# A change to a kernel

A Trainium2 kernel in raw Bass. Each change is traced through the code before it is run; then its result is given, and at the end why.

## The inputs

From the reference program:

~~~python
kernel_name = 'mk_early_fusion_embed_d2_tok_img768_r4_c01d93'
~~~

The reference program's inputs, by name, type and shape:

~~~text
x: float32 [16, 3, 112, 112]
x_txt: int32 [16, 77]
mask_BS_i1_0: int32 [16, 77]
L0_tok_W: float32 [192, 3840]
L0_tok_b: float32 [192]
L0_tok_gamma: float32 [192]
L0_tok_beta: float32 [192]
L0_txt_word_emb: float32 [30522, 192]
L0_txt_pos_emb: float32 [128, 192]
L0_txt_type_emb: float32 [2, 192]
L0_txt_ln_gamma: float32 [192]
L0_txt_ln_beta: float32 [192]
L0_attn_proj: float32 [64, 16]
L0_attn_ln1_g: float32 [192]
L0_attn_ln1_b: float32 [192]
L0_attn_ln2_g: float32 [192]
L0_attn_ln2_b: float32 [192]
L0_attn_W1: float32 [192, 768]
L0_attn_b1: float32 [768]
L0_attn_W2: float32 [768, 192]
L0_attn_b2: float32 [192]
L0_ffn_enc_w: float32 [192, 64]
L0_ffn_enc_b: float32 [64]
L0_ffn_sw_w: float32 [64, 8]
L0_ffn_sw_b: float32 [8]
L0_ffn_w1: float32 [8, 192, 64]
L0_ffn_b1: float32 [8, 64]
L0_ffn_w2: float32 [8, 64, 192]
L0_ffn_b2: float32 [8, 192]
L1_attn_W_q: float32 [192, 192]
L1_attn_W_k: float32 [192, 192]
L1_attn_W_v: float32 [192, 192]
L1_attn_W_o: float32 [192, 192]
L1_ffn_frac: float32 [2, 256]
L1_ffn_Wq: float32 [192, 192]
L1_ffn_bq: float32 [192]
L1_ffn_Wk: float32 [192, 192]
L1_ffn_bk: float32 [192]
L1_ffn_Wv: float32 [192, 192]
L1_ffn_bv: float32 [192]
L1_ffn_Wo: float32 [192, 192]
L1_ffn_bo: float32 [192]
L1_ffn_gamma: float32 []
L1_ffn_ln1_g: float32 [192]
L1_ffn_ln1_b: float32 [192]
L1_ffn_ln2_g: float32 [192]
L1_ffn_ln2_b: float32 [192]
L1_ffn_Wg: float32 [4, 192]
L1_ffn_bg: float32 [4]
L1_ffn_W1: float32 [4, 192, 768]
L1_ffn_b1: float32 [4, 768]
L1_ffn_W2: float32 [4, 768, 192]
L1_ffn_b2: float32 [4, 192]
~~~

## The kernel

This version passes the check below. Parts that the changes do not touch are left out, as marked.

~~~python
from contextlib import ExitStack
import concourse.bass as bass
from concourse import mybir
F32 = mybir.dt.float32
BF16 = mybir.dt.bfloat16
I32 = mybir.dt.int32
ALU = mybir.AluOpType
ACT = mybir.ActivationFunctionType
AX = mybir.AxisListType
B = 16
TI = 49
TT = 77
T = TI + TT
D = 192
KC = 96
# ... lines 16 to 27 left out
F = 768
FC = F // 128
HK = 64
NH = D // HK
FP = FC // 2
G = 4
GT = G * T
NG = B // G
# ... lines 36 to 38 left out
E1 = 4
# ... lines 40 to 42 left out
TB = D - TA
# ... lines 44 to 47 left out
def program(nc, p1, tokw, tok_b, ids, types, word_emb, type_emb, rows_in, text_in, eps_in, vecs, favor_in, f_w1, f_b1, f_w2,
            enc_w, sw_w, x_w1, x_b1, x_w2, x_b2, a_w, g_w, gate_w, gate_bias, m_w1, m_b1, m_w2, m_b2, gamma,
            rope, ident_in, centre_in, same_in, causal_in, expand_in, iota_in, out):
    with ExitStack() as ctx:
# ... lines 52 to 55 left out
        bank = ctx.enter_context(nc.psum_tensor("bank", [128, 8, 512], F32))
# ... lines 57 to 74 left out
        xhid = fbuf[:, 0:C0 * GT].rearrange("p (f t) -> p f t", f=C0)
        xsn = fbuf[0:T, C0 * GT:C0 * GT + G * D].rearrange("p (t d) -> p t d", t=G)
# ... lines 77 to 82 left out
        w_f1 = sb("w_f1", [128, NH, FP, 128])
        w_fb1 = sb("w_fb1", [128, FC])
        w_f2 = sb("w_f2", [128, FC, D])
# ... lines 86 to 93 left out
        w_gate = sb("w_gate", [128, NH, E1])
        gate_b = sb("gate_b", [T, E1])
        w_mb1 = sb("w_mb1", [128, E1, FC])
        w_mb2 = sb("w_mb2", [E1, D])
        w_m1 = sb("w_m1", [128, E1, NH, FP, 128])
        w_m2 = sb("w_m2", [128, E1, FC, D])
# ... lines 100 to 111 left out
        hid = work[:, 0:FC * GT].rearrange("p (f t) -> p f t", f=FC)
        acc = work[0:T, FC * GT:FC * GT + G * D].rearrange("p (t d) -> p t d", t=G)
        twice = work[0:T, FC * GT + G * D:FC * GT + 3 * G * D].rearrange("p (t c r d) -> p t c r d", t=G, c=NH, r=2)
        xt3 = sb("xt3", [128, NH, GT])
        pairs = fbuf[0:T, 0:2 * G * D].rearrange("p (t c r d) -> p t c r d", t=G, c=NH, r=2)
# ... lines 117 to 163 left out
        enct = sb("enct", [R0 + 1, GT])
# ... lines 165 to 171 left out
        oht = sb("oht", [E0, GT])
        ohtb = sb("ohtb", [E0, GT], BF16)
# ... lines 174 to 176 left out
        def S(name):
            if name not in sems:
                sems[name] = sem(name)
            return sems[name]
        early = [(ident[:], ident_in[0]), (w_f[:], favor_in), (rowtab[:], rows_in), (typerows[:], type_emb.partition_broadcast(T)),
                 (types_sb[:], types), (tokb[:], tok_b), (textrow[:], text_in), (epsrow[:], eps_in)]
        weights = [(w_f1[:], f_w1), (w_fb1[:], f_b1),
                   (w_f2[:], f_w2), (w_enc[:], enc_w), (w_sw[:], sw_w), (w_x1[:], x_w1), (w_xb1[:], x_b1),
                   (w_x2[:], x_w2), (w_xb2[:], x_b2), (iota8[:], iota_in), (w_a[:], a_w), (ropes[:], rope),
                   (centre[:], centre_in), (same[:], same_in), (w_g[:], g_w), (gamma_sb[:], gamma.partition_broadcast(T)),
                   (w_gate[:], gate_w), (gate_b[:], gate_bias.partition_broadcast(T)), (w_mb1[:], m_b1), (w_mb2[:], m_b2)]
        late = [(w_m1[:], m_w1), (w_m2[:], m_w2)]
        NW = len(weights)
        block = ctx.enter_context(nc.Block())
        @block.sync
        def _(sp):
            sp.dma_start(ids_sb[:], ids).then_inc(S("ids_in"), 16)
            for u in range(PF // 2):
                cs = slice(2 * u, 2 * u + 2)
                sp.dma_start(tokw_sb[:, cs], tokw[:, cs]).then_inc(S(f"tok_in{u}"), 16)
                sp.dma_start(grids[:, 0, cs], p1[0, :, cs].rearrange("p c (n y x) -> p c n y x", n=G, y=8)).then_inc(S(f"tok_in{u}"), 16)
            sp.dma_start(grids[:, 1], p1[1].rearrange("p c (n y x) -> p c n y x", n=G, y=8)).then_inc(S("p1_in1"), 16)
            sp.dma_start(vec[:], vecs.partition_broadcast(T)).then_inc(S("vec_in"), 16)
            for k in range(2, NG):
                sp.wait_ge(S("tok_mm"), k - 1)
                sp.dma_start(grids[:, k % 2], p1[k].rearrange("p c (n y x) -> p c n y x", n=G, y=8)).then_inc(S("p1_in1" if k % 2 else "tok_in0"), 16)
                if k == 2:
                    for dst, src in weights:
                        sp.dma_start(dst, src).then_inc(S("weights_in"), 16)
            for dst, src in late:
                sp.dma_start(dst, src).then_inc(S("late_in"), 16)
            for b, n in ((0, G), (G, G), (2 * G, G), (3 * G, 2), (3 * G + 2, 2)):
                sp.wait_ge(S("final"), b + n)
                sp.dma_start(out[b:b + n].rearrange("b t d -> t b d"), stream[:, b:b + n, :]).then_inc(S("out_done"), 16)
            sp.wait_ge(S("out_done"), 16 * (NG + 1))
        def hidden_bank(k, c):
            return (6, 3 if k == NG - 1 else 7)[c % 2]
        def mask_bank(k, c):
# ... lines 215 to 220 stand in the diff
            return not isinstance(k, int) or 0 <= k < B
        @block.gpsimd
        def _(pool):
            nc.gpsimd.memset(ones[:], 1.0).then_inc(S("pool_const"), 1)
            nc.gpsimd.memset(feps[:], 1e-4).then_inc(S("pool_const"), 1)
            nc.gpsimd.memset(halves[:, 0, :], -0.5).then_inc(S("pool_const"), 1)
            nc.gpsimd.memset(halves[:, 1, :], 0.5).then_inc(S("pool_const"), 1)
            nc.gpsimd.memset(xpad[:], 0.0).then_inc(S("pool_const"), 1)
            pool.wait_ge(S("pool_const"), 5)
            nc.gpsimd.memset(xpad[:, :, :, ONE:ONE + 1], 1.0).then_inc(S("pool_const"), 1)
            nc.gpsimd.memset(qp[:, :, :, :, T:TQ], 1e-4).then_inc(S("pool_const"), 1)
            pool.wait_ge(S("ids_in"), 16)
            for b in range(B):
                pool.indirect_dma_start(stream[TI:T, b, :], None, word_emb, bass.IndirectOffsetOnAxis(ids_sb[:, b:b + 1], 0)).then_inc(S(f"words_in{b // G}"), 16)
            pool.dma_start(identb[:], ident_in[0]).then_inc(S("cast_in"), 16)
            pool.dma_start(causal[:], causal_in).then_inc(S("cast_in"), 16)
            pool.dma_start(expand[:], expand_in).then_inc(S("cast_in"), 16)
            pool.wait_ge(S("pool_const"), 7)
            rs = [0]
            def inverse_deviation(P, n, lo=0):
                rs[0] += 1
                pool.wait_ge(S("var_ready"), rs[0])
                nc.gpsimd.tensor_tensor(rstd[0:P, lo:lo + n], var[0:P, lo:lo + n], halves[0:P, 0, 0:n], ALU.pow).then_inc(S("rstd_ready"), 1)
            def attention_tokens(n, k):
                if n == "a":
                    if inside(k - G):
                        pool.wait_ge(S("a_xtmm"), k - G + 1)
                    dst = xs[:, k % G, :]
                else:
                    dst = x1[:, k, :]
                nc.gpsimd.tensor_scalar(dst, stream[:, k, :], mean[:, k:k + 1], rstd[:, k:k + 1],
                                        ALU.subtract, ALU.mult).then_inc(S(n + "_xs"), 1)
            def causal_slot(s):
                if inside(s + 5):
                    attention_tokens("a", s + 5)
                if inside(s):
                    probs = prt[:, s % 2].rearrange("p j (c t) -> p (j c) t", t=T)
# ... lines 258 to 357 left out
        def _(dve):
# ... lines 359 to 432 left out
            def finished_moments(x, k, eps, dst):
                rows, mean_, var_, msum_, mdif_ = (group(x[part], k % NG) for part in ("st", "mean", "var", "msum", "mdif"))
                nc.vector.tensor_tensor(msum_, rows[:, :, 1], rows[:, :, 4], ALU.add)
                nc.vector.tensor_tensor(mdif_, rows[:, :, 1], rows[:, :, 4], ALU.subtract)
                done(nc.vector.tensor_tensor(var_, rows[:, :, 2], rows[:, :, 5], ALU.add))
# ... lines 438 to 441 left out
            def text_sums(k):
                rows = slice(0, T)
                words = stream[rows, G * k:G * k + G, :]
                dve.wait_ge(S(f"words_in{k}"), 16 * G)
                done(nc.vector.tensor_tensor(words, words, rowtab[rows, 0, :].unsqueeze(1).to_broadcast([T, G, D]), ALU.add))
                for b in range(G * k, G * k + G):
                    ins = nc.vector.scalar_tensor_tensor(stream[rows, b, :], typerows[rows, 1, :], typef[rows, b:b + 1], stream[rows, b, :],
# ... lines 449 to 535 left out
            def doubled(shift, r, dst=twice):
                nc.vector.tensor_tensor(dst[:, :, :, r, :], xs[:].rearrange("p t (c d) -> p t c d", d=HK),
                                        vec[:, shift, :].rearrange("p (c d) -> p c d", d=HK).unsqueeze(1).to_broadcast([T, G, NH, HK]),
# ... lines 539 to 650 left out
            def take_routes(k):
                dve.wait_ge(S("x_oht"), k + 1)
                nc.vector.tensor_copy(oht[:], bank[0:E0, 0, 0:GT])
                nc.vector.tensor_copy(ohtb[:], bank[0:E0, 0, 0:GT]).then_inc(S("x_ohts"), 1)
            def masked(k, c):
                dve.wait_ge(S("x_hid"), C0 * k + c + 1)
                dve.wait_ge(S("x_mask"), C0 * k + c + 1)
                nc.vector.tensor_tensor(xhid[:, c, :], xhid[:, c, :], bank[:, mask_bank(k, c), 0:GT], ALU.mult).then_inc(S("x_masked"), 1)
# ... lines 659 to 793 left out
                    attended("g", s - 1)
                if inside(s + 1):
                    scaled_queries(s + 1)
                if inside(s + 3):
                    keys(s + 3)
                if inside(s + 2):
                    variances(s + 2)
                if inside(s - 2):
                    count_attended("g", s - 2)
            ready = []
            for s in range(FILL, B + 2 + LEAD):
                causal_slot(s)
                if s >= G + 1 and (s - 1) % G == 0 and inside(s - G - 1):
                    stats[0] += G
                    deviations(T, G, 1e-5, s - G - 1)
                q = s - LEAD
                standard_slot(q)
                if q in (5, 9, 13, 17):
                    stats[0] += G
                    ready.append(deviations(T, G, 1e-5, q - 5))
                if q == 9:
                    mixture_rows(0)
                if q in (10, 11):
                    mixture_pairs(0, q - 10)
            dve.wait_ge(S("g_sum"), B)
            def expert_sums(g, e, ts=range(G)):
                for t in ts:
                    dve.wait_ge(S("n_y"), 2 * NG + 16 * g + (4 * e + (t | 1) + 1))
                    if e == 2:
                        dve.wait_ge(S("m_bsum"), 4 * g + (t + 1))
                    elif e > 0:
                        dve.wait_ge(S("m_acc"), 16 * g + (4 * e + t - 3))
                    start = pairs[:, t, :, 0, :] if e == 0 else acc[:, t, :].rearrange("p (c d) -> p c d", d=HK)
                    y = bank[0:T, 4 + t // 2, t % 2 * D:(t % 2 + 1) * D]
                    nc.vector.scalar_tensor_tensor(acc[:, t, :].rearrange("p (c d) -> p c d", d=HK), y.rearrange("p (c d) -> p c d", d=HK),
                                                   pe_[:, t, E1 + e:E1 + e + 1], start, ALU.mult, ALU.add).then_inc(S("m_acc"), 1)
            def mixture_slot(g):
                dve.wait_ge(S("m_logits"), g + 1)
                raw = lg[:, :, E1:2 * E1]
                done(nc.vector.tensor_tensor(raw.rearrange("p (r h) e -> p h r e", h=2),
                                             bank[0:T, 0:2, 0:2 * E1].rearrange("p h (r e) -> p h r e", e=E1),
                                             gate_b[:].unsqueeze(1).unsqueeze(1).to_broadcast([T, 2, 2, E1]), ALU.add))
                softmax(E1, raw, "m", g + 1)
                p4, o1, o2 = pe_[:, :, 0:E1], onehot[:, :, 0:E1], one2[:, :, 0:E1]
                done(first_of(o1, p4, 2))
                done(nc.vector.scalar_tensor_tensor(lg[:, :, 0:E1], o1, -2.0, p4, ALU.mult, ALU.add))
                done(first_of(o2, lg[:, :, 0:E1], 2))
                done(nc.vector.tensor_tensor(o1, o1, o2, ALU.add))
                nc.vector.tensor_tensor(pe_[:, :, E1:2 * E1], o1, p4, ALU.mult).then_inc(S("m_comb"), 1)
                dve.wait_ge(S("m_comb"), g + 1)
                expert_sums(g, 0)
                dve.wait_ge(S("m_combt"), g + 1)
                nc.vector.tensor_copy(oht[0:E1, :], bank[0:E1, 0, 0:GT]).then_inc(S("m_combts"), 1)
                expert_sums(g, 1)
                for t in range(G):
                    dve.wait_ge(S("m_b"), g + 1)
                    dve.wait_ge(S("m_acc"), 16 * g + (4 + t + 1))
                    nc.vector.tensor_tensor(acc[:, t, :], acc[:, t, :], bank[0:T, t // 2, t % 2 * D:(t % 2 + 1) * D], ALU.add).then_inc(S("m_bsum"), 1)
                if g + 1 < NG:
                    mixture_rows(g + 1)
                    mixture_pairs(g + 1, 0)
                    mixture_pairs(g + 1, 1)
                expert_sums(g, 2)
                if g < NG - 1:
                    expert_sums(g, 3)
                    final_moments(g, range(G))
                    final_rows(g, range(G), g + 1)
                else:
                    for p in range(2):
                        expert_sums(g, 3, range(2 * p, 2 * p + 2))
                        final_moments(g, range(2 * p, 2 * p + 2))
                    for p in range(2):
                        final_rows(g, range(2 * p, 2 * p + 2), g + 1 + p)
                dve.wait_ge(S("final"), G * g + G)
            def final_moments(g, ts):
                dve.wait_ge(S("m_acc"), 16 * g + 12 + ts[-1] + 1)
                for t in ts:
                    ins = nc.vector.bn_stats(st[:, t, :], acc[:, t, :])
                done(ins)
                moments(T, len(ts), 1e-5, done, ts[0]).then_inc(S("m_var"), 1)
            def final_rows(g, ts, n):
# ... lines 875 to 884 left out
        def _(act):
# ... lines 886 to 890 left out
            def take_images(k):
# ... lines 892 to 894 left out
                nc.scalar.activation(tokt[:, 0:G * TI], bank[:, 5 if k == 1 else 4, 0:G * TI], ACT.Identity, bias=tokb[:, 0:1]).then_inc(S("tok_sb"), 1)
                nc.scalar.activation(tokt[:, G * TI:G * TI * 3 // 2], bank[:, 5 if k == 1 else 4, G * TI:G * TI * 3 // 2], ACT.Identity,
                                     bias=tokb[:, 1:2]).then_inc(S("tok_sb"), 1)
            def raw_norms(k):
                act.wait_ge(S("raw_ready"), k + 1)
                for b in range(G * k, G * k + G):
                    nc.scalar.activation(stream[:, b, :], stream[:, b, :], ACT.Identity, bias=raw["back"][:, b:b + 1],
                                         scale=raw["rstd"][:, b:b + 1]).then_inc(S("raw_norm"), 1)
            def first_norm(b):
                act.wait_ge(S("emb_ready"), b // G + 1)
                nc.scalar.activation(x1[:, b, :], stream[:, b, :], ACT.Identity, bias=emb["back"][:, b:b + 1],
                                     scale=emb["rstd"][:, b:b + 1]).then_inc(S("f_x1"), 1)
            def second_norm(k):
# ... lines 908 to 910 left out
                nc.scalar.activation(fx[:, k % 2, :], stream[:, k, :], ACT.Identity, bias=back2[:, k:k + 1],
                                     scale=scale2[:, k:k + 1]).then_inc(S("f_xs"), 1)
            def gelu_tokens(g, t):
                act.wait_ge(S("n_xtmm"), G * g + t + 1)
                nc.scalar.copy(xt3[:, :, t * T:(t + 1) * T], bank[:, t % 2 if g else 4, 0:NH * T].rearrange("p (c t) -> p c t", c=NH)).then_inc(S("n_xt"), 1)
            def gelu_pair(g, p):
                act.wait_ge(S("n_hmm"), FP * g + p + 1)
                for h in range(2):
                    f = 2 * p + h
                    nc.scalar.activation(hid[:, f, :], bank[:, 2 + h, 0:GT], ACT.Gelu, bias=w_fb1[:, f:f + 1]).then_inc(S("n_hid"), 1)
            def kernel_slot(s):
                if inside(s + 4):
                    second_norm(s + 4)
                if inside(s + 1):
# ... lines 925 to 927 left out
                    nc.scalar.activation(ek[:, (s + 1) % 2], ek[:, (s + 1) % 2], ACT.Identity, bias=feps[0:T, 0:1]).then_inc(S("f_ek"), 1)
# ... lines 929 to 957 left out
            def doubled_tokens(g, ts=range(G)):
                for t in ts:
                    act.wait_ge(S("n_xtmm"), B + G * g + t + 1)
                    nc.scalar.copy(xt3[:, :, t * T:(t + 1) * T], bank[:, mixture_bank(g, t), 0:NH * T].rearrange("p (c t) -> p c t", c=NH)).then_inc(S("n_xt"), 1)
            def route_tokens(k):
                act.wait_ge(S("x_xtmm"), k + 1)
                nc.scalar.copy(xtg[0:KC, :, :], bank[0:KC, 0:2, 0:GT]).then_inc(S("x_xt"), 1)
            def encoded(k):
                act.wait_ge(S("x_encmm"), k + 1)
                nc.scalar.copy(enct[0:R0, :], bank[0:R0, 0, 0:GT]).then_inc(S("x_enc"), 1)
# ... lines 968 to 970 left out
            def routed_hidden(k, c):
                act.wait_ge(S("x_hmm"), C0 * k + c + 1)
                nc.scalar.activation(xhid[:, c, :], bank[:, hidden_bank(k, c), 0:GT], ACT.Gelu, bias=w_xb1[:, c:c + 1]).then_inc(S("x_hid"), 1)
# ... lines 974 to 1021 left out
            def take_attended(n, k):
                act.wait_ge(S(n + "_otmm"), k + 1)
                nc.scalar.copy(ot[0:KC, 0, :, :], bank[0:KC, 6, 0:NK * T].rearrange("p (c t) -> p c t", c=NK)).then_inc(S(n + "_ot"), 1)
            def causal_slot(s):
                if inside(s + 2):
                    take_heads("a", s + 2)
                if inside(s + 3):
                    act.wait_ge(S("a_vmm"), s + 4)
                    nc.scalar.copy(vpad[:, (s + 3) % VB, :, 0:HD], bank[0:T, 4, 256:256 + D].rearrange("p (h d) -> p h d", d=HD)).then_inc(S("a_v"), 1)
                if inside(s + 4):
                    act.wait_ge(S("a_xtmm"), s + 5)
                    nc.scalar.copy(xt[0:KC, s % 2, :, :], bank[0:KC, 4, 0:NK * T].rearrange("p (c t) -> p c t", c=NK)).then_inc(S("a_xt"), 1)
                if inside(s - 1):
                    take_output("a", s - 1)
                if inside(s):
                    exponentials("a", s)
                if inside(s + 1):
                    take_shifted("a", s + 1)
                if inside(s - 1):
                    take_attended("a", s - 1)
            def standard_slot(s):
                if inside(s + 2):
                    take_heads("g", s + 2)
                if inside(s - 1):
                    take_output("g", s - 1)
                if inside(s + 4):
                    act.wait_ge(S("g_xtmm"), s + 5)
                    nc.scalar.copy(xtc[:, s % 2].rearrange("p a c t -> p (a c t)"), bank[0:KC + 1, 4, 0:2 * NK * T]).then_inc(S("g_xt"), 1)
                if inside(s):
                    exponentials("g", s)
                if inside(s - 1):
                    take_attended("g", s - 1)
                if inside(s + 3):
                    act.wait_ge(S("g_qvmm"), s + 4)
                    nc.scalar.copy(pads[:, s % 3, 0, :, 0:HD], bank[0:T, 4, 0:D].rearrange("p (h d) -> p h d", d=HD)).then_inc(S("g_qv"), 1)
                    nc.scalar.copy(vpad[:, (s + 4) % VB, :, 0:HD], bank[0:T, 4, D:2 * D].rearrange("p (h d) -> p h d", d=HD)).then_inc(S("g_qv"), 1)
                if inside(s + 1):
                    take_shifted("g", s + 1)
# ... lines 1060 to 1066 stand in the diff
                network_slot(s)
            for s in range(FILL, B + 2 + LEAD):
# ... lines 1069 to 1085 stand in the diff
            for g in range(NG):
                mixture_slot(g)
        @block.tensor
        def _(pe):
            mm = nc.tensor.matmul
            def image_product(k, w, grid, part, dy, dx, first, last):
                if part == 0:
                    return mm(bank[:, 5 if k == 1 else 4, 0:G * TI], w[:, 0:TA], grid[:, :, dy:dy + 7, dx:dx + 7], start=first, stop=last,
                              skip_group_check=True)
                for q in range(2):
                    ins = mm(bank[TB * q:TB * q + TB, 5 if k == 1 else 4, G * TI:G * TI * 3 // 2], w[:, TA:D],
                             grid[:, 2 * q:2 * q + 2, dy:dy + 7, dx:dx + 7], start=first, stop=last, skip_group_check=True)
                return ins
            def image_products(k, lo, hi):
                taps = ((1, 1), (1, 0), (0, 1), (0, 0))
                for n in range(lo, hi):
                    part, c, shift = n // (PF * SHIFTS), (n % (PF * SHIFTS)) // SHIFTS, n % SHIFTS
                    if n == 0:
                        if k > 1:
                            pe.wait_ge(S("tok_sb"), 2)
                        if k > 2:
                            pe.wait_ge(S("tok_in"), 2 * k)
                        pe.wait_ge(S("p1_in1" if k % 2 else "tok_in0"), 16 * ((k + 1) // 2) if k % 2 else 48)
                    dy, dx = taps[shift]
                    ins = image_product(k, tokw_sb[:, c, 1 + shift, :], grids[:, k % 2, c], part, dy, dx, n % (PF * SHIFTS) == 0,
                                        n % (PF * SHIFTS) == PF * SHIFTS - 1)
                if hi == 2 * PF * SHIFTS:
                    ins.then_inc(S("tok_mm"), 1)
            def first_image_products():
                taps = ((1, 1), (1, 0), (0, 1), (0, 0))
                for u in range(PF // 2):
                    pe.wait_ge(S(f"tok_in{u}"), 32)
                    pe.wait_ge(S("tokw_ready"), (3, 5, 8)[u])
                    for c in (2 * u, 2 * u + 1):
                        for part in range(2):
                            for shift in range(SHIFTS):
                                dy, dx = taps[shift]
                                ins = image_product(0, tokw_sb[:, c, 1 + shift, :], grids[:, 0, c], part, dy, dx, c == 0 and shift == 0 and part == 0,
                                                    c == PF - 1 and shift == SHIFTS - 1)
                ins.then_inc(S("tok_mm"), 1)
            def images_back(k, p):
# ... lines 1127 to 1130 left out
                for i in range(2):
                    n = 2 * p + i
                    nc.tensor.transpose(back[:, i * D:i * D + TA], tokt[:, n * TI:(n + 1) * TI], ident[:])
                    rows = slice(TB * p, TB * p + TB)
                    ins = nc.tensor.transpose(back[:, i * D + TA:(i + 1) * D], tokt[rows, (G + i) * TI:(G + i + 1) * TI], ident[rows, rows])
# ... lines 1136 to 1156 left out
            def token_features(x, which, first, name):
                for c in range(NQ):
                    for j in range(2):
                        ins = mm(bank[0:T, first + j, c * 2 * M:(c + 1) * 2 * M], x[halves_of(j), c * T:(c + 1) * T], w_f[halves_of(j), which, :],
# ... lines 1161 to 1173 left out
            def kernel_slot(s):
# ... lines 1175 to 1182 left out
                if inside(s):
# ... lines 1184 to 1186 left out
                    for c in range(NQ):
                        for j in range(2):
                            n = 2 * c + j
                            ins = mm(bank[:, 3, n * 2 * PAD:(n + 1) * 2 * PAD], ek[:, s % 2, j, c * 2 * M:(c + 1) * 2 * M],
# ... lines 1191 to 1193 left out
                if inside(s + 2):
                    pe.wait_ge(S("f_kd"), s + 3)
                    mm(bank[0:T, 0, 384:384 + HEADS], ones[:], kdiag[:], start=True, stop=True).then_inc(S("f_kb"), 1)
                if inside(s + 1):
                    pe.wait_ge(S("f_ekexp"), s + 2)
                    for c in range(NQ):
                        for j in range(2):
                            ins = mm(bank[:, 1 + j, c * T:(c + 1) * T], w_f[halves_of(j), 1, :], xsh[halves_of(j), c * T:(c + 1) * T],
# ... lines 1202 to 1209 left out
                if inside(s):
# ... lines 1211 to 1214 left out
                    for c in range(NQ):
                        for j in range(2):
                            ins = mm(bank[HK * j:HK * j + HK, 7, c * TQ:(c + 1) * TQ], cb[:, 2 * c + j, :], qp[:, s % 2, j, c, :],
# ... lines 1218 to 1234 left out
            def gelu_tokens(g, t):
                pe.wait_ge(S("n_xs"), 2 * g + 2)
                if g == 0 and t > 0:
                    pe.wait_ge(S("n_xt"), t)
                elif t >= 2:
                    pe.wait_ge(S("n_xt"), G * g + t - 1)
                for c in range(NH):
# ... lines 1242 to 1247 left out
            def gelu_hidden(g, p):
                pe.wait_ge(S("n_xt"), G * g + G)
                pe.wait_ge(S("n_hid"), FC * g + 2 * p)
                if p < 2 and g > 1:
                    pe.wait_ge(S("x_masked"), C0 * (g - 1))
                for c in range(NH):
                    for h in range(2):
                        ins = mm(bank[:, 2 + h, 0:GT], w_f1[halves_of(h), c, p, :], xt3[halves_of(h), c, :], start=(c == 0), stop=(c == NH - 1))
                ins.then_inc(S("n_hmm"), 1)
            def gelu_outputs(g, pair):
                if g > 1:
                    pe.wait_ge(S("x_sum"), G * (g - 1))
                for i in range(2):
                    t = 2 * pair + i
                    for f in range(FC):
                        if t == 0:
                            pe.wait_ge(S("n_hid"), FC * g + f + 1)
                        ins = mm(bank[0:T, 4 + pair, i * D:(i + 1) * D], hid[:, f, t * T:(t + 1) * T], w_f2[:, f, :],
                                 start=(f == 0), stop=(f == FC - 1))
                ins.then_inc(S("n_y"), 1)
            def route_tokens(k):
                pe.wait_ge(S("x_xs"), k + 1)
                for c in range(NK):
                    for t in range(G):
                        ins = nc.tensor.transpose(bank[0:KC, c, t * T:(t + 1) * T], xsn[:, t, c * KC:(c + 1) * KC], ident[0:T, 0:T])
                ins.then_inc(S("x_xtmm"), 1)
            def doubled_tokens(g, ts):
                pe.wait_ge(S("n_xs"), 2 * (NG + g) + 2)
                for t in ts:
                    if t >= 2:
                        pe.wait_ge(S("n_xt"), B + G * g + t - 1)
                    for c in range(NH):
                        ins = nc.tensor.transpose(bank[:, mixture_bank(g, t), c * T:(c + 1) * T], pairs[:, t, c, :, :].rearrange("p r d -> p (r d)"), ident[0:T, 0:T])
                    ins.then_inc(S("n_xtmm"), 1)
            def gates(g):
                pe.wait_ge(S("n_xt"), B + G * g + G)
                for r in range(G // 2):
                    for c in range(NH):
                        for h in range(2):
                            rows = slice(HK * h, HK * h + HK)
                            t = 2 * r + h
                            ins = mm(bank[0:T, h, r * E1:(r + 1) * E1], xt3[rows, c, t * T:(t + 1) * T], w_gate[rows, c, :],
                                     start=(c == 0), stop=(c == NH - 1))
                ins.then_inc(S("m_logits"), 1)
            def hidden_pair(w, p, pair):
                pe.wait_ge(S("n_hid"), FC * NG + 2 * max(pair - 1, 0))
# ... lines 1294 to 1300 stand in the diff
                    if t == 0:
                        pe.wait_ge(S("n_hid"), FC * NG + chunks + f + 1)
                    ins = mm(bank[0:T, 4 + t // 2, t % 2 * D:(t % 2 + 1) * D], hid[:, f, t * T:(t + 1) * T], w[:, f, :], start=(f == 0), stop=(f == FC - 1))
                ins.then_inc(S("n_y"), 1)
            def encode(k):
                pe.wait_ge(S("x_xt"), k + 1)
                pe.wait_ge(S("tail_ready"), 1)
                for c in range(NK):
                    kc = KC + (c == NK - 1)
                    ins = mm(bank[0:R0, 0, 0:GT], w_enc[0:kc, c, :], xtg[0:kc, c, :], start=(c == 0), stop=(c == NK - 1))
                ins.then_inc(S("x_encmm"), 1)
            def logits(k):
                pe.wait_ge(S("x_enc"), k + 1)
                for t in range(G):
                    ins = mm(bank[0:T, 1, t * E0:(t + 1) * E0], enct[:, t * T:(t + 1) * T], w_sw[:], start=True, stop=True)
                ins.then_inc(S("x_logits"), 1)
            def routes(k):
                pe.wait_ge(S("x_onehot"), k + 1)
                for t in range(G):
                    ins = nc.tensor.transpose(bank[0:E0, 0, t * T:(t + 1) * T], onehot[:, t, :], ident[0:T, 0:T])
                ins.then_inc(S("x_oht"), 1)
            def routed_hidden(k, c):
                if c == 0:
                    pe.wait_ge(S("f_at"), B)
                    pe.wait_ge(S("x_ohts"), k + 1)
                    if k == NG - 1:
                        pe.wait_ge(S("x_masked"), C0 * k)
                if c >= 2:
                    pe.wait_ge(S("x_hid"), C0 * k + c - 1)
                    pe.wait_ge(S("x_masked"), C0 * k + c - 1)
                for h in range(NK):
                    ins = mm(bank[:, hidden_bank(k, c), 0:GT], w_x1[:, h, c * 128:(c + 1) * 128], xtg[0:KC, h, :], start=(h == 0), stop=(h == NK - 1))
                ins.then_inc(S("x_hmm"), 1)
                if c < 2 and k + 1 < NG:
                    pe.wait_ge(S("n_hid"), FC * (k + 2))
                mm(bank[:, mask_bank(k, c), 0:GT], expand[:, c * 128:(c + 1) * 128], ohtb[:], start=True, stop=True).then_inc(S("x_mask"), 1)
            def routed_outputs(k, ts=range(G)):
                if k + 1 < NG and ts[0] == 0:
                    pe.wait_ge(S("n_sum"), 2 * (k + 1) + 2)
                for t in ts:
                    y = bank[0:T, out_bank(k, t), t % 2 * D:(t % 2 + 1) * D]
                    for c in range(C0):
                        if t == 0:
                            pe.wait_ge(S("x_masked"), C0 * k + c + 1)
                        mm(y, xhid[:, c, t * T:(t + 1) * T], w_x2[:, c, :], start=(c == 0), stop=False)
                    ins = mm(y, oht[:, t * T:(t + 1) * T], w_xb2[:], start=False, stop=True)
# ... lines 1347 to 1400 left out
            def scores(n, k):
# ... lines 1402 to 1404 left out
                if n == "a":
                    if k == 0:
                        pe.wait_ge(S("x_sum"), B)
                    for j in range(QB):
                        mm(bank[0:T, j, 0:SB], identb[0:T, 0:T], causal[:], start=True, stop=False, skip_group_check=True)
                for c in range(NQ):
                    cols = slice(c * T, c * T + T)
                    for j in range(QB):
                        ins = mm(bank[0:T, j, cols], qkt[strip(j), k % 3, 0, cols], qkt[strip(j), k % 3, 1, cols],
                                 start=(n == "g"), stop=True, skip_group_check=True)
                ins.then_inc(S(n + "_s"), 1)
            def shifted_scores(n, k):
# ... lines 1417 to 1419 left out
                for c in range(NQ):
                    cols = slice(c * T, c * T + T)
                    for j in range(QB):
                        ins = mm(bank[0:T, j, cols], qkt[strip1(j), k % 3, 1, cols], qpt[strip1(j), cols], start=True, stop=True)
# ... lines 1424 to 1445 left out
            def values(n, k):
# ... lines 1447 to 1451 left out
                for c in range(NQ):
                    cols = slice(c * T, c * T + T)
                    for j in range(QB):
                        ins = mm(bank[PAD * j:PAD * j + PAD, 6, cols], vpad[:, (k + (n == "g")) % VB, QB * c + j, :], prt[:, k % 2, j, cols],
# ... lines 1456 to 1467 left out
            def output_projection(n, w, k):
                pe.wait_ge(S(n + "_ot"), k + 1)
                for c in range(NK):
                    kc = KC + (c == NK - 1 and n == "g")
                    ins = mm(bank[0:T, 6, 256:256 + D], ot[0:kc, 0, c, :], w[0:kc, c, 3 * D:4 * D], start=(c == 0), stop=(c == NK - 1))
                ins.then_inc(S(n + "_o"), 1)
            def project(out_, tokens, w, rows, col, width):
                for c in range(NK):
                    ins = mm(out_, tokens[0:rows, c, :], w[0:rows, c, col:col + width], start=(c == 0), stop=(c == NK - 1))
# ... lines 1477 to 1496 left out
                if inside(s):
                    shifted_scores("a", s)
                if inside(s - 1):
                    output_back("a", s - 1)
                if inside(s + 3):
                    pe.wait_ge(S("a_v"), s + 4)
                    if inside(s + 4):
                        pe.wait_ge(S("a_xt"), s + 5)
                    project(bank[0:T, 4, 0:2 * D], xt[:, (s + 3) % 2], w_a, KC, 0, 2 * D).then_inc(S("a_qkmm"), 1)
                if inside(s + 1):
                    shifted_queries("a", s + 1)
                if inside(s - 1):
                    attended_transposes("a", s - 1)
            def centred_products(k):
                pe.wait_ge(S("g_k"), k + 1)
                pe.wait_ge(S("g_qv"), 2 * k + 2)
                for c in range(NQ):
                    keys = pads[:, k % 3, 1, QB * c:QB * c + QB, :]
                    ins = mm(bank[:, 4, c * QB * HD:(c + 1) * QB * HD], keys.rearrange("p h d -> p (h d)"), keys[:, :, 0:HD],
                             start=True, stop=True)
                ins.then_inc(S("g_c"), 1)
            def query_forms(k):
                pe.wait_ge(S("g_cb"), k + 1)
                pe.wait_ge(S("g_qkt"), k + 1)
                for c in range(NQ):
                    ins = mm(bank[0:T, 7, 256 + c * QB * HD:256 + (c + 1) * QB * HD], qkt[:, k % 3, 0, c * T:(c + 1) * T], cbd[:, c, :],
                             start=True, stop=True)
                ins.then_inc(S("g_cq"), 1)
            def centred_tokens(k):
                pe.wait_ge(S("g_xs"), k + 1)
                if inside(k - 2):
                    pe.wait_ge(S("g_cb"), k - 1)
                if inside(k - 1):
                    pe.wait_ge(S("g_xt"), k)
                rows = KC + 1
                for c in range(NK):
                    nc.tensor.transpose(bank[0:rows, 4, c * T:(c + 1) * T], x1w[:, k, c * KC:c * KC + rows], ident[0:T, 0:T])
# ... lines 1534 to 1540 stand in the diff
                    centred_products(s + 2)
                if inside(s - 2):
                    output_projection("g", w_g, s - 2)
                if inside(s + 2):
                    head_transposes("g", s + 2)
                if inside(s - 1):
                    values("g", s - 1)
                if inside(s + 4):
                    centred_tokens(s + 4)
                if inside(s):
                    shifted_scores("g", s)
                if inside(s - 1):
                    output_back("g", s - 1)
                if inside(s + 3):
                    pe.wait_ge(S("g_xt"), s + 4)
# ... lines 1556 to 1561 stand in the diff
                    query_forms(s + 2)
                if inside(s + 3):
                    if inside(s + 4):
                        pe.wait_ge(S("g_xt"), s + 5)
                    elif inside(s + 2):
                        pe.wait_ge(S("g_cb"), s + 3)
                    project(bank[0:T, 4, 0:2 * D], xtc[:, (s + 3) % 2, 0], w_g, KC + 1, 0, 2 * D).then_inc(S("g_qvmm"), 1)
                if inside(s + 1):
                    shifted_queries("g", s + 1)
            pe.wait_ge(S("weights_in"), 16 * NW)
            for s in range(NG + 1):
                network_slot(s)
            pe.wait_ge(S("tail_ready"), 2)
            for s in range(FILL, B + 2 + LEAD):
# ... lines 1576 to 1599 stand in the diff
                        pe.wait_ge(S("m_bsum"), G * g + G)
                        doubled_tokens(g + 1, (0, 1))
                    for t in range(G):
                        if t % 2 == 0 and E1 * g + e > 0:
                            pe.wait_ge(S("m_acc"), G * (E1 * g + e - 1) + t + 2)
                        outputs(w_m2[:, e], t, FC * (E1 * g + e))
                        if t == 1 and e == E1 - 1 and g + 1 < NG:
                            doubled_tokens(g + 1, (2, 3))
                    if e == 1:
                        pe.wait_ge(S("m_combts"), g + 1)
                        for t in range(G):
                            ins = mm(bank[0:T, t // 2, t % 2 * D:(t % 2 + 1) * D], oht[0:E1, t * T:(t + 1) * T], w_mb2[:], start=True, stop=True)
                        ins.then_inc(S("m_b"), 1)
            for g in range(NG):
                mixture_slot(g)
def kernel(**inputs):
    import numpy as np
    import concourse.bacc as bacc
    from concourse.bass_utils import run_bass_kernel_spmd
    a = {k: np.asarray(x) for k, x in inputs.items()}
    nc = bacc.Bacc("TRN2", target_bir_lowering=False, num_devices=1)
    half = 8
    def quadrant_rows(w):
        n = w.shape[0]
        w = w.reshape(n, 2, half, 2, half, 3).transpose(0, 1, 3, 2, 4, 5)
        return w.reshape(n, 2, 2, half * half * 3)
    x = a["x"].reshape(B, 3, 14, half, 14, half)
    blocks = np.arange(-1, 15) % 14
    x = x[:, :, blocks][:, :, :, :, blocks]
    x = x.reshape(B, 3, 8, 2, half, 8, 2, half).transpose(3, 6, 4, 7, 1, 0, 2, 5)
    p1 = x.reshape(PF, 128, NG, G, 8, 8).transpose(2, 1, 0, 3, 4, 5).reshape(NG, 128, PF, G * 64)
    wt = quadrant_rows(a["L0_tok_W"].reshape(D * 5, 16, 16, 3)).reshape(D, 5, 2, 2, D)
    wt = np.stack([wt[:, 0, ::-1, ::-1]] + [wt[:, k] for k in range(1, 5)])
    tokw = wt.reshape(5, D, PF, 128).transpose(3, 2, 0, 1)
    def chunks(w, k=KC):
        return w.reshape(w.shape[0] // k, k, w.shape[1]).transpose(1, 0, 2)
    def paired(w):
        n = w.shape[1] // 256
        return w.reshape(NH, HK, n, 2, 128).transpose(3, 1, 0, 2, 4).reshape(128, NH, n, 128)
# ... lines 1639 to 1652 left out
    rows = np.zeros((T, 3, D), np.float32)
    rows[TI:, 0] = a["L0_txt_pos_emb"][:TT]
    rows[:, 1] = np.where(image, a["L0_tok_gamma"], a["L0_txt_ln_gamma"])
    rows[:, 2] = np.where(image, a["L0_tok_beta"], a["L0_txt_ln_beta"])
# ... lines 1657 to 1674 left out
    arrays = {
        "p1": p1, "tokw": tokw, "tok_b": tokb, "ids": a["x_txt"].T, "types": types,
        "word_emb": a["L0_txt_word_emb"], "type_emb": a["L0_txt_type_emb"], "rows_in": rows, "text_in": text, "eps_in": eps,
        "vecs": vecs, "favor_in": favor, "f_w1": paired(a["L0_attn_W1"]), "f_b1": a["L0_attn_b1"].reshape(FC, 128).T,
# ... lines 1679 to 1683 left out
        "gate_w": np.tile(a["L1_ffn_Wg"].T.reshape(NH, HK, E1).transpose(1, 0, 2), (2, 1, 1)), "gate_bias": a["L1_ffn_bg"],
        "m_w1": np.stack([paired(w) for w in a["L1_ffn_W1"]], axis=1),
        "m_b1": a["L1_ffn_b1"].reshape(E1, FC, 128).transpose(2, 0, 1),
        "m_w2": a["L1_ffn_W2"].reshape(E1, FC, 128, D).transpose(2, 0, 1, 3), "m_b2": a["L1_ffn_b2"],
# ... lines 1688 to 1697 left out
~~~

## The check

Each version is built for the chip and then run in the instruction-level simulator with its race detector on. The run must end, and the outputs must be finite and agree with the reference within bounds. A version can fail by a data race, a semaphore race, a deadlock, NaN or inf, wrong values, a read of memory that it has not written, or a refusal by the build. The simulator fills memory that was never written with NaN and refuses most reads of bytes that still belong to an earlier tile. The race detector takes semaphore waits and drains, with what follows from them, as order. Queue order serves between TensorE's matmuls and transposes, except in the row-tile case below; on another engine it does not order a compute instruction's write after an earlier compute instruction's read, whatever the distance. It also counts as data races, when nothing orders them, two engines on one PSUM bank and 32-partition quadrant, reads included; two matmuls from different row tiles of one tiling mode into one bank and quadrant; and two Pool instructions in which different Q7 cores both read or both write the same 16 partitions, the cores being counted from each operand's start partition. A wait on an engine's compute instruction covers its earlier compute instructions. Most reads of SBUF or PSUM bytes last written under another tensor's name are refused, padding included.

## Change 1, to the kernel above

~~~diff
--- before.py
+++ after.py
@@ -215,6 +215,12 @@
             return (2, 1 if k == NG - 1 else 3)[c % 2]
         def out_bank(k, t):
             return (0 if k == NG - 1 else 4) + t // 2
+        def pair_bank(pair, h):
+            if pair in (0, 2):
+                return (4, 7)[h]
+            if pair == 1:
+                return 2 + h
+            return 2 + 4 * (pair % 2) + h
         def mixture_bank(g, t):
             return (4, 7)[t % 2] if g == 0 else t % 2
         def inside(k):
@@ -1060,7 +1066,7 @@
             def expert_hidden(g, e, f):
                 pair = FP * (E1 * g + e) + f // 2
                 act.wait_ge(S("n_hmm"), FP * NG + pair + 1)
-                nc.scalar.activation(hid[:, f, :], bank[:, 2 + 4 * (pair % 2) + f % 2, 0:GT], ACT.Relu, bias=w_mb1[:, e, f:f + 1]).then_inc(S("n_hid"), 1)
+                nc.scalar.activation(hid[:, f, :], bank[:, pair_bank(pair, f % 2), 0:GT], ACT.Relu, bias=w_mb1[:, e, f:f + 1]).then_inc(S("n_hid"), 1)
             nc.scalar.activation(spare[:], ident[0:1, 0:1], ACT.Gelu)
             act.wait_ge(S("weights_in"), 16 * NW)
             for s in range(NG + 1):
@@ -1069,17 +1075,17 @@
                 causal_slot(s)
                 q = s - LEAD
                 standard_slot(q)
-                if q in (14, 15):
-                    doubled_tokens(0, (2 * q - 28, 2 * q - 27))
-                if q == 16:
-                    expert_hidden(0, 0, 0)
-                    expert_hidden(0, 0, 1)
+                if q in (13, 14):
+                    doubled_tokens(0, (2 * q - 26, 2 * q - 25))
+                if q in (15, 16, 17):
+                    expert_hidden(0, 0, 2 * q - 30)
+                    expert_hidden(0, 0, 2 * q - 29)
             def mixture_slot(g):
                 for e in range(E1):
                     if e == 1:
                         act.wait_ge(S("m_lg"), g + 1)
                         nc.scalar.activation(lg[:, :, 0:E1], lg[:, :, 0:E1], ACT.Exp).then_inc(S("m_exp"), 1)
-                    for f in range(2 if E1 * g + e == 0 else 0, FC):
+                    for f in range(FC if E1 * g + e == 0 else 0, FC):
                         expert_hidden(g, e, f)
                 if g + 1 < NG:
                     doubled_tokens(g + 1)
@@ -1294,7 +1300,7 @@
                 for c in range(NH):
                     for h in range(2):
                         rows = slice(HK * h, HK * h + HK)
-                        ins = mm(bank[:, 2 + 4 * (pair % 2) + h, 0:GT], w[rows, c, p, :], xt3[rows, c, :], start=(c == 0), stop=(c == NH - 1))
+                        ins = mm(bank[:, pair_bank(pair, h), 0:GT], w[rows, c, p, :], xt3[rows, c, :], start=(c == 0), stop=(c == NH - 1))
                 ins.then_inc(S("n_hmm"), 1)
             def outputs(w, t, chunks):
                 for f in range(FC):
@@ -1534,7 +1540,21 @@
                 for c in range(NK):
                     ins = mm(bank[0:rows, 4, (NK + c) * T:(NK + c + 1) * T], x1w[:, k, c * KC:c * KC + rows], centre[:], start=True, stop=True)
                 ins.then_inc(S("g_xtmm"), 1)
+            def mixture_begin(s):
+                if s == B - 2:
+                    doubled_tokens(0, (2, 3))
+                if s == B - 1:
+                    pe.wait_ge(S("late_in"), 16 * len(late))
+                    pe.wait_ge(S("n_xt"), B + G)
+                    hidden_pair(w_m1[:, 0], 0, 0)
+                if s == B:
+                    gates(0)
+                    hidden_pair(w_m1[:, 0], 1, 1)
+                if s == B + 1:
+                    hidden_pair(w_m1[:, 0], 2, 2)
             def standard_slot(s):
+                if s == B + 1:
+                    mixture_begin(s)
                 if inside(s + 1):
                     scores("g", s + 1)
                 if inside(s + 2):
@@ -1556,6 +1576,8 @@
                     if inside(s + 2):
                         pe.wait_ge(S("g_qkt"), s + 3)
                     project(bank[0:T, 7, 0:D], xtc[:, (s + 3) % 2, 1], w_g, KC + 1, 2 * D, D).then_inc(S("g_kmm"), 1)
+                if s in (B - 2, B - 1, B):
+                    mixture_begin(s)
                 if inside(s - 1):
                     attended_transposes("g", s - 1)
                 if inside(s + 2):
@@ -1576,24 +1598,20 @@
                 causal_slot(s)
                 q = s - LEAD
                 standard_slot(q)
-                if q in (14, 15):
+                if q == 13:
                     pe.wait_ge(S("g_prod"), B)
-                    doubled_tokens(0, (2 * q - 28, 2 * q - 27))
-                if q == 16:
-                    pe.wait_ge(S("late_in"), 16 * len(late))
-                    gates(0)
-                    hidden_pair(w_m1[:, 0], 0, 0)
+                    doubled_tokens(0, (0, 1))
             def mixture_slot(g):
                 if g > 0:
                     gates(g)
                 for e in range(E1):
-                    for p in range(1 if E1 * g + e == 0 else 0, FP):
+                    for p in range(FP if E1 * g + e == 0 else 0, FP):
                         if e == 1 and p == FP - 1:
                             pe.wait_ge(S("m_comb"), g + 1)
                             for t in range(G):
                                 ins = nc.tensor.transpose(bank[0:E1, 0, t * T:(t + 1) * T], pe_[:, t, E1:2 * E1], ident[0:T, 0:T])
                             ins.then_inc(S("m_combt"), 1)
-                        if E1 * g + e == 0 and p == 1:
+                        if E1 * g + e == 1 and p == 0:
                             pe.wait_ge(S("g_sum"), B)
                         hidden_pair(w_m1[:, e], p, FP * (E1 * g + e) + p)
                     if e == E1 - 1 and g + 1 < NG:
~~~

### Trace

1. The diff, hunk by hunk.
 - New `pair_bank(pair, h)`: pairs 0 and 2 map to banks (4, 7), pair 1 to (2, 3), and the others to `2 + 4 * (pair % 2) + h`.
 - ACT `expert_hidden`: reads `pair_bank(pair, f % 2)`, writes `hid`, increments `n_hid`.
 - ACT loop: `doubled_tokens(0, ...)` moves from q 14, 15 to q 13, 14. `expert_hidden(0, 0, ·)` now runs at q 15, 16, 17, two chunks each. ACT `mixture_slot` issues none for pairs 0 to 2.
 - PE `hidden_pair`: its output bank is `pair_bank(pair, h)`.
 - PE `mixture_begin(s)`: tokens 2, 3 at 14; `late_in`, `n_xt` and pair 0 at 15; gates and pair 1 at 16; pair 2 at 17.
 - PE `standard_slot`: `mixture_begin` stands at the head for 17, and before `attended_transposes` for 14 to 16.
 - PE loop: `g_prod` wait and tokens 0, 1 at q 13.
 - PE `mixture_slot`: no hidden pairs for the first expert; the `g_sum` wait moves to expert 1, p = 0.

2. Counts. Six chunks make `FC` = 6 and `FP` = 3; `B` = 16, `NG` = 4. `n_hid` stands at 24 after the first network. ACT chunks f = 0..5 of expert 0 raise it to 25..30. q 15 does f 0, 1; q 16 does f 2, 3; q 17 does f 4, 5, since `2 * q - 30` gives 4 there. The loop `range(FILL, B + 2 + LEAD)` ends at q = 17, so all six chunks run once. `n_hmm` waits are 12 + pair + 1, and PE issues pairs 0, 1, 2 in that order. Counts agree.

3. Token transposes. PE writes t = 0 to bank 4 and t = 1 to bank 7 at q 13; ACT copies them at q 13, so `n_xt` becomes 17 and 18. PE slot 14 has t = 2 waiting for `B + G * g + t - 1` = 17 and t = 3 for 18. Both come from ACT's slot 13, so no cycle appears. The last bank 4 user is `centred_products(15)` in slot 13; `query_forms(15)` waits `g_cb` 16 before the transposes. Bank 7 rests on `g_prod` 16, whose increment is in lines left out; whether DVE can reach it by then cannot be read here.

4. Pair 0 at slot 15 writes banks 4 and 7. Can it overwrite tokens not yet copied? `pe.wait_ge(S("n_xt"), B + G)` is 20, the last copy. It also orders the `xt3` reads. The two row tiles (rows 0:64, 64:128) go to different banks, so the row-tile rule holds.

5. Gates and pair 1 at slot 16, banks 0 and 1, then 2 and 3. The scores of k = 15 were written in slots 14 and 15. `values("g", 15)` precedes `mixture_begin(16)` and consumes the probabilities made from those scores; its waits are in lines left out. Pair 1's own wait is `n_hid` 24 + 2 * max(0, 0) = 24, which adds nothing. This place stays open on the printed lines, with no fault shown.

6. Pair 2 at the head of slot 17, banks 4 and 7. Its wait is 24 + 2 * 1 = 26: ACT has finished f 0 and 1, the readers of pair 0 in banks 4 and 7. That closes the reuse against pair 0.

7. Pair 3 goes to banks 6 and 7 while pair 2 used bank 7. Its wait is 24 + 2 * 2 = 28, which does not cover f = 5 (30). Is bank 7 overwritten early? Pair 3 is issued for e = 1, after all `outputs` of e = 0. Output t = 0 waits `FC * NG + chunks + f + 1` at f = 5, i.e. 30. PE runs in order, so pair 3 follows ACT's read of bank 7. This suspicion closes.

8. That same `outputs` call writes bank 4 itself. Is it ordered after ACT's read of pair 2 in bank 4? In `mixture_slot(0)`, e = 0: `gates` is skipped, `range(FP, FP)` is empty, the `E1 - 1` branch is skipped, and the `m_acc` wait needs `E1 * g + e > 0`, so it is skipped. The first call is `outputs(w_m2[:, 0], 0, 0)`. At f = 0 it waits `n_hid` ≥ 25 and then issues `mm(bank[0:T, 4 + t // 2, ...], ..., start=(f == 0), ...)` with t = 0: bank 4, columns 0:192, partitions 0:126.

9. The reader is ACT at q = 17: `expert_hidden(0, 0, 4)` waits `n_hmm` 15, then reads `bank[:, pair_bank(2, 0), 0:GT]`, bank 4, columns 0:504, all partitions, and raises `n_hid` to 29. PE writes bank 4 for f = 0, 1, 2, 3 having waited only 25, 26, 27, 28. Only the f = 4 product waits 29. The first four writes are therefore not ordered after the read.

10. Could something between pair 2 and `outputs` supply the order? In slot 17 `inside(16)` and above are false, leaving `inside(s - 2)`, that is `output_projection("g", w_g, 15)`, which waits `g_ot` 16. ACT raises that in `take_attended("g", 15)` at slot 16, before f = 4. The old `g_sum` wait now stands after these outputs, and DVE's `g_sum` concerns attention, not this ACT read. The n_hid values 25 to 28 come from slots 15 and 16, all ahead of f = 4 on ACT.

11. Does TensorE's order help? It orders pair 2 before the outputs, but the reader is on ACT. The Trainium skill's PSUM page says TensorE and ScalarE touching one bank and quadrant at once is a collision, which the hardware does not arbitrate. The start product also replaces columns 0:192 that ACT needs as hidden values. Before the change pair 2 was in banks 2 and 3, apart from the outputs' banks 4 and 5; the new mapping takes that away.

12. Remaining places. `n_y` counts are unchanged for `expert_sums`. Pair 4 (banks 2, 3) waits 24 + 6 = 30, beyond pair 1's reads. Pair 5 is in 6 and 7 and waits 32, covering pair 3. `hid` chunk 0 for expert 1 waits on pair 3's `n_hmm`, issued after the expert 0 outputs. No further fault appears.

13. Ranking. The deciding fault is the pair 2 bank 4 read on ACT against the first expert output write on TensorE, unordered on every schedule. The open points (`g_prod`, score banks) rest on unseen lines and show no failure. Forecast: the race detector reports a PSUM data race in bank 4.

Verdict before the run: it fails with a data race (chance of passing: 4 in 100).

### Result

The version failed with a data race.

~~~text
PsumBankConflict: PSUM bank conflict (core 0): Activation READ(bank) and the earlier PE WRITE(bank) both use PSUM bank 4, partitions 0-31, and nothing orders them: the earlier instruction is PE instruction #3486 and engine Activation is only synchronized with PE instructions through #3480.
Prior Instruction I-9042 :  PE Matmult wait:S[n_hid]>=28 out=[dt.float32@bank_set+2048:[[4096, 126], [1, 192]]] in=[dt.float32@w_m2_set+576:[[4608, 128], [1, 192]], dt.float32@work_set+1512:[[5760, 128], [1, 126]]] start_tensor_calc=False stop_tensor_calc=False tile_size=(128, 128) tile_position=(0, 0) 
Current Instruction I-4218 : ACT Activation wait:S[n_hmm]>=15 out=[dt.float32@work_set+2016:[[5760, 128], [1, 504]]] in=[dt.float32@bank_set+2048:[[4096, 128], [1, 504]], dt.float32@w_mb1_set+4:[[24, 128], [1, 1]], 1, 0] func=ActivationFunctionType.Relu  update:S[n_hid]++1
~~~

## Trying a fix

Steps 8 and 9 hold. The prior matmul is the f = 3 output (`n_hid` >= 28); the current Activation is chunk 4 of pair 2 (`n_hmm` >= 15). The first output must wait for chunk 4's increment, 24 + 5 = 29, which keeps the new bank mapping.

~~~diff
--- before.py
+++ after.py
@@ -1619,4 +1619,6 @@
                         doubled_tokens(g + 1, (0, 1))
                     for t in range(G):
+                        if t == 0 and E1 * g + e == 0:
+                            pe.wait_ge(S("n_hid"), FC * NG + FC - 1)
                         if t % 2 == 0 and E1 * g + e > 0:
                             pe.wait_ge(S("m_acc"), G * (E1 * g + e - 1) + t + 2)
~~~

Waiting for 29 puts every bank 4 output after ACT's read for f = 4. That read needs only `n_hmm` 15, raised by pair 2 earlier on PE, so no cycle arises. Bank 7 stays covered by 30 in the outputs and bank 6 by `g_sum` before pair 3. The remaining risk is a second fault around the moved `g_sum` wait, among readers of banks 4 and 5 in left-out lines; it seems small. Chance of passing: 88 in 100.

The patched version passed the check.

The run confirms that the wait for 29, with the change's banks and slots kept, passes the check; the patched version was not run on a chip. The patch cures the fault. It gives up the overlap of the first four products of expert 0's first output with ACT's work up to chunk 4. No run tested a hunk of the change alone, the moved `g_sum` wait included. The printed code shows no other place to mend.

## Why change 1 failed

The rule is that two engines may not use one bank and 32-partition quadrant unordered; it comes from the message and the PSUM page. TensorE's queue order does not cover an ACT reader. Before the change the waits per chunk had only `hid` to protect, because pair 2 and the outputs used different banks.

A chip would be exposed too: the PSUM page gives a collision error with wrong data, and an early `start` product could replace columns 0:192 before ACT reads them (not run).

The trace in hindsight. The forecast was right. Steps 8 and 9 decided it, and step 10 ruled out other cover in the printed code; the message agrees. Step 3 (`g_prod`) and step 5 (score banks) rested on left-out lines; the patched version keeps both places as they were and passed the check. Step 12 named no second fault, and none showed.

To carry over. When accumulators move to other PSUM banks and work is hoisted, check each bank's next writer: a per-chunk wait on the producer's counter protects the operand chunk, and may let the first products write the bank before a later chunk's reader has run.
